# A change to a kernel

A Trainium2 kernel in Tile. Each change is traced through the code before it is run; then its result is given, and at the end why.

## The inputs

From the reference program:

~~~python
kernel_name = 'mk_conv_seq_d1_conv_nchw512_10f044'
def setup_inputs(seed: int = 0):
    np.random.seed(seed)
    _w = jnp.asarray
    def _rec_inputs():
        import jax
        import jax.numpy as jnp
        _gk = jax.random.key(seed)
        x = 7.22e-05 + 1 * jax.random.normal(jax.random.fold_in(_gk, 1), (16, 512, 32, 32), jnp.float32)
        return x
    x = _rec_inputs()
    def _L0_conv_setup():
        import jax, jax.numpy as jnp
        import numpy as np
        NUM_HEADS = 4
        NUM_GROUPS = 8
        EPS = 1e-05
        key = jax.random.key(seed)
        ks = jax.random.split(key, 4)
        b, c, h, w = (16, 512, 32, 32)
        x = jax.random.normal(ks[0], (b, c, h, w), dtype=jnp.float32)
        norm_gamma = jnp.ones((c,), dtype=jnp.float32)
        norm_beta = jnp.zeros((c,), dtype=jnp.float32)
        qkv_w = jax.random.normal(ks[1], (3 * c, c), dtype=jnp.float32) * c ** (-0.5)
        qkv_b = jnp.zeros((3 * c,), dtype=jnp.float32)
        proj_w = jax.random.normal(ks[2], (c, c), dtype=jnp.float32) * c ** (-0.5)
        proj_b = jnp.zeros((c,), dtype=jnp.float32)
        return {'x': x, 'norm_gamma': norm_gamma, 'norm_beta': norm_beta, 'qkv_w': qkv_w, 'qkv_b': qkv_b, 'proj_w': proj_w, 'proj_b': proj_b}
    _L0_conv_all = _L0_conv_setup()
    _L0_conv_in = {k: v for k, v in _L0_conv_all.items() if k in ('norm_gamma', 'norm_beta', 'qkv_w', 'qkv_b', 'proj_w', 'proj_b', )}
    del _L0_conv_all
    return {
        "x": x,
        "L0_conv_norm_gamma": _L0_conv_in["norm_gamma"],
        "L0_conv_norm_beta": _L0_conv_in["norm_beta"],
        "L0_conv_qkv_w": _L0_conv_in["qkv_w"],
        "L0_conv_qkv_b": _L0_conv_in["qkv_b"],
        "L0_conv_proj_w": _L0_conv_in["proj_w"],
        "L0_conv_proj_b": _L0_conv_in["proj_b"],
    }
~~~

## The kernel

This version passes the check below. Parts that the changes do not touch are left out, as marked.

~~~python
import heapq
import math
from contextlib import ExitStack, nullcontext
import concourse.bass as bass
import concourse.tile as tile
from concourse import mybir
from concourse.bass import ds, ts
from concourse.masks import make_identity
from concourse._compat import with_exitstack
F32 = mybir.dt.float32
F32R = mybir.dt.float32r
I32 = mybir.dt.int32
AF = mybir.ActivationFunctionType
ALU = mybir.AluOpType
AX = mybir.AxisListType
P = 128
HEADS = 4
GROUPS = 8
EPS = 1e-5
BLK = 32
HALF = 512
C12 = 4096.0
DOWN = 1.0 - 2.0**-13
UP = 1.0 + 1.0 / C12
SEED = -C12 / (C12 + 1.0)
LIMIT = 1e20
def plain(t):
    return t.bitcast(F32)
class Norm:
    def __init__(self, nc, gn, ps, avg, neghalf, gamma, beta, ncc, n, tags=("acc", "acc")):
        self.tags = tags
        self.nc, self.gn, self.ps, self.avg, self.neghalf = nc, gn, ps, avg, neghalf
        self.gamma, self.beta, self.ncc, self.n = gamma, beta, ncc, n
        self.pin = lambda ins: ins
    def chunk(self, mv, x, c):
        for step in self.chunk_steps(mv, x, c):
            step()
    def chunk_steps(self, mv, x, c):
        nc = self.nc
        st = self.gn.tile([P, self.n // HALF, 6], F32, tag="st", name="st")
        def half(h):
            return nc.vector.bn_stats(st[:, h, :], x[:, ts(h, HALF)])
        def whole():
            return nc.vector.bn_aggr(mv[:, c, :], st.rearrange("p h s -> p (h s)"))
        return [lambda h=h: half(h) for h in range(self.n // HALF)] + [whole]
    def group(self, mv, first=0):
        for step in self.group_steps(mv, first):
            step()
        return self.result
    def group_steps(self, mv, first=0, sign=1.0):
        nc, gn, k = self.nc, self.gn, mv.shape[1]
        t = {}
        def tile_(n):
            t[n] = gn.tile([P, k], F32, tag=n, name=n)
            return t[n]
        def bank(n):
            tag = self.tags[n == "pv"]
            t[n] = self.ps.tile([P, HALF], F32, tag=tag, name=n)[:, :k]
            return t[n]
        def scale():
            ins = nc.vector.tensor_mul(tile_("sc"), t["rstd"], self.gamma[:, first : first + k])
            self.result = t["mu"], t["sc"]
            return ins
        return [
            lambda: nc.tensor.matmul(bank("pm"), self.avg, mv[:, :, 0], start=True, stop=True),
            lambda: nc.vector.tensor_sub(tile_("d"), mv[:, :, 0], t["pm"]),
            lambda: nc.vector.tensor_mul(tile_("d2"), t["d"], t["d"]),
            lambda: nc.vector.tensor_add(tile_("vv"), t["d2"], mv[:, :, 1]),
            lambda: nc.vector.tensor_scalar_mul(tile_("mu"), t["pm"], sign),
            lambda: nc.tensor.matmul(bank("pv"), self.avg, t["vv"], start=True, stop=True),
            lambda: nc.vector.tensor_scalar_add(tile_("ve"), t["pv"], EPS),
            lambda: nc.gpsimd.tensor_tensor(
                tile_("rstd"), t["ve"], self.neghalf[:, :k], ALU.pow
            ),
            scale,
        ]
    def shift(self, mu, sc, first=0):
        nc, k = self.nc, mu.shape[1]
        t = self.gn.tile([P, k], F32, tag="t", name="t")
        self.pin(nc.vector.tensor_mul(t, mu, sc))
        sh = self.gn.tile([P, k], F32, tag="sh", name="sh")
        self.pin(nc.vector.tensor_sub(sh, self.beta[:, first : first + k], t))
        return sh
    def apply(self, xn, x, sc, sh, c, on_scalar):
        i = slice(c, c + 1)
        if on_scalar:
            return self.nc.scalar.activation(
                xn, x, AF.Identity, bias=sh[:, i], scale=sc[:, i]
            )
        return self.nc.vector.tensor_scalar(xn, x, sc[:, i], sh[:, i], ALU.mult, ALU.add)
# ... lines 91 to 103 left out
):
    nc = tc.nc
    B, C, N = x.shape
    NCC = C // P
    NH2 = N // HALF
    NB = N // P
    GC = C // GROUPS
    SCALE = 1.0 / math.sqrt(C // HEADS)
    assert C // HEADS == P and P % GC == 0 and GC % 32 == 0 and NCC == 4 and NH2 == 2
    dims = (B, C, N, NCC, NH2, NB, GC, SCALE)
    const = ctx.enter_context(tc.tile_pool(name="const", bufs=1))
    avg = const.tile([P, P], F32, name="avg")
    neghalf = const.tile([P, NCC], F32, name="neghalf")
    gamma_sb = const.tile([P, NCC], F32, name="gamma_sb")
    beta_sb = const.tile([P, NCC], F32, name="beta_sb")
    qkb_sb = const.tile([P, 2 * NCC], F32, name="qkb_sb")
    vb_sb = const.tile([P, NCC], F32, name="vb_sb")
    projb_sb = const.tile([P, NCC], F32, name="projb_sb")
    flag = const.tile([1, 1], I32, name="flag")
# ... lines 123 to 126 left out
    redo = nc.values_load(flag[0:1, 0:1], min_val=0, max_val=1,
                          skip_runtime_bounds_check_because="a comparison's result: 0 or 1")
    with tc.If(redo > 0, label="redo"):
        with ExitStack() as general:
            general_path(general, tc, x, sources, out, consts, dims)
class Job:
    def __init__(self, name, needs, first, second, finish, passes, whole=False):
        self.name, self.needs, self.whole = name, needs, whole
        self.first, self.second, self.finish = first, second, finish
        self.cost = 2 * (0.857 if whole else 3 * 0.227) * passes
WHOLE_COST, MAIN_COST, CROSS_COST = 2 * 0.857, 4 * 0.227, 2 * 0.227
PARTS = (0, 1)
FOLLOW = ((2, 3), (3, 4), (0, 5), (4, 6), (1, 7), (5, 8), (6, 9), (7, 10))
ORDER = ((1,), (6,), (7,), (5, 3), (4,), (2,))
FACTOR_A = {1: "a11", 2: "a12", 3: "s4", 4: "a22", 5: "s1", 6: "s2", 7: "s3"}
FACTOR_B = {1: "b11", 2: "b21", 3: "b22", 4: "t4", 5: "t1", 6: "t2", 7: "t3"}
SUMS_A = (("s1", "+", "a21", "a22"), ("s2", "-", "s1", "a11"), ("s3", "-", "a11", "a21"),
          ("s4", "-", "a12", "s2"))
SUMS_B = {"t1": ("b12", "b11"), "t2": ("b22", "t1"), "t3": ("b22", "b12"), "t4": ("t2", "b21")}
def fast_path(ctx, tc, x, sources, out, consts, flag, dims):
    nc = tc.nc
    B, C, N, NCC, NH2, NB, GC, SCALE = dims
    gamma, beta, qkv_wT, qk_b, v_b, proj_wT, proj_b = sources
    avg, neghalf, gamma_sb, beta_sb, qkb_sb, vb_sb, projb_sb = consts
    DRAM, PSUM = bass.MemoryType.DRAM, bass.MemoryType.PSUM
    KAPPA = SCALE * UP**3
    KC = NCC // 2
    PAIRS = NB // 2
    PRODUCTS = [p for some in ORDER for p in some]
    one = ctx.enter_context(tc.tile_pool(name="one", bufs=1))
    big = ctx.enter_context(tc.tile_pool(name="big", bufs=53))
    lpool = ctx.enter_context(tc.tile_pool(name="l", bufs=1))
    gn = ctx.enter_context(tc.tile_pool(name="gn", bufs=2))
    dpool = ctx.enter_context(tc.tile_pool(name="rows", bufs=4, space=DRAM))
    kept = ctx.enter_context(tc.tile_pool(name="kept", bufs=1, space=DRAM))
    ps = ctx.enter_context(tc.tile_pool(name="ps", bufs=3, space=PSUM))
    ps_o = ctx.enter_context(tc.tile_pool(name="ps_o", bufs=1, space=PSUM))
    latest = {}
    def pin(ins):
        latest[ins.ins.engine] = tc.keep_in_program_order(ins)
        return ins
    act, dve, pool, sp, pe = nc.scalar, nc.vector, nc.gpsimd, nc.sync, nc.tensor
    def title(*key):
        return "_".join(map(str, key))
    def whole_tile(name, dtype=F32):
        return big.tile([P, N], dtype, tag="big", name=name)
    def two_banks(name):
        return ps.tile([P, N], F32, tag="acc", name=name)
    done = set()
    def three(*key):
        return [whole_tile(title(*key, i), F32R) for i in range(3)]
    def part_steps(t, a, side, on_scalar, key):
        h, s, r = t
        hf, sf = plain(h), plain(s)
        def upper():
            if on_scalar:
                pin(act.mul(h, a(), DOWN))
            else:
                pin(dve.tensor_scalar_mul(h, a(), DOWN))
        def last():
            pin(dve.scalar_tensor_tensor(r, sf, -C12, hf, ALU.mult, ALU.add))
            done.add(key)
        if side == "x":
            return [upper, lambda: pin(dve.tensor_sub(s, a(), hf)), last]
# ... lines 191 to 194 left out
    def parts(key, a, side, on_scalar=False):
        t = three(*key)
        return t, part_steps(t, a, side, on_scalar, key)
    kept_w, wt, raw_w = {}, {}, {}
    for key in [("qk", p) for p in PRODUCTS] + [(k, i) for k in ("v", "proj") for i in range(2)]:
        for i in range(3):
            n = title("kept", *key, i)
            kept_w[key, i] = kept.tile([P, N], F32, tag=n, name=n)
    def new_w(b, key):
        wt[b, key] = three("w", b, *key)
    def load_w(b, key):
        t = wt[b, key] = [None] * 3
        for i in (1, 0, 2):
            t[i] = whole_tile(title("w", b, *key, i), F32R)
            pin(sp.dma_start(plain(t[i]), kept_w[key, i]))
        for k in range(2):
            done.add(("w", b, key, k))
    def load_raw(key, t):
        site, i = key
        raw_w[key] = t
        for k in range(2):
            m, u = 2 * i + k, t[:, ts(k, HALF)]
            if site == "v":
                pin(sp.dma_start(u, qkv_wT[ts(m, P), 2 * C : 3 * C]))
            else:
                pin(sp.dma_start(
                    u.rearrange("p (c n) -> p c n", c=NCC),
                    proj_wT.rearrange("(c p) n -> p c n", p=P)[:, :, ts(m, P)],
                ))
# ... lines 224 to 237 left out
    def factor_sums(g):
        def sum_(to, sign, i, j):
            f = dve.tensor_add if sign == "+" else dve.tensor_sub
            to, i, j = (raw_w[n][:, ts(g, HALF)] for n in (to, i, j))
            pin(f(to, i, j))
        return [lambda s=s: sum_(*s) for s in SUMS_A]
    def make_w(b, key, k, on_scalar=True):
        if (b, key) not in wt:
            new_w(b, key)
        w = [t[:, ts(k, HALF)] for t in wt[b, key]]
        source = raw_w[FACTOR_A[key[1]] if key[0] == "qk" else key][:, ts(k, HALF)]
        return part_steps(w, lambda: source, "w", on_scalar, ("w", b, key, k))
    def keep_w(b, key):
        for i in range(3):
            pin(pool.dma_start(kept_w[key, i], plain(wt[b, key][i])))
    raw_b, part_b, qkr, qp, kp, vs, vp, os_, op = {}, {}, {}, {}, {}, {}, {}, {}, {}
    def qk_job(b, p, g):
        key, name = ("qk", p), FACTOR_B[p]
        def a(k, c, w):
            return wt[b, key][k][:, ds(g * HALF + (w * KC + c) * P, P)]
        def moving(k, c):
            return part_b[b, name][k][:, ts(c, HALF)]
        def first():
            return [(w, a(1, c, w), moving(2, c)) for w in range(2) for c in range(KC)]
        def second():
            return [(w, a(k, c, w), moving(k // 2, c))
                    for w in range(2) for c in range(KC) for k in (0, 2)]
        def finish(banks):
            if p == PRODUCTS[0]:
                for w in range(2):
                    for h in (2 * g, 2 * g + 1):
                        qkr[b, w, h] = whole_tile(title("qk", b, w, h))
            for w in range(2):
                add(banks[:, ts(w, HALF)], w)
            done.add(("qk", b, p, g))
        def add(bank, w):
            c11, c12 = (qkr[b, w, 2 * g][:, ts(i, HALF)] for i in range(2))
            c21, c22 = (qkr[b, w, 2 * g + 1][:, ts(i, HALF)] for i in range(2))
            m = w * HEADS + 2 * g
            if p == 1:
                pin(act.activation(c11, bank, AF.Identity, bias=qkb2[:, m : m + 1]))
            elif p == 6:
                pin(dve.tensor_add(c12, bank, c11))
            elif p == 7:
                i = 2 * g + w
                pin(dve.scalar_tensor_tensor(
                    c21, bank, qkb_step[:, i : i + 1], c12, ALU.add, ALU.add
                ))
            elif p == 5:
                pin(dve.tensor_add(c22, bank, c21))
                pin(dve.tensor_add(c12, bank, c12))
            elif p == 3:
                pin(dve.tensor_add(c12, bank, c12))
            elif p == 4:
                pin(dve.tensor_sub(c21, c21, bank))
            else:
                pin(dve.tensor_add(c11, bank, c11))
        return Job(("qk", b, p, g), [("w", b, key, g), ("xp", b, name)], first, second, finish, KC)
    def whole_qk_job(b, w, h):
        m, g = w * HEADS + h, h // 2
        def weights(c):
            t = raw_w[f"a{h % 2 + 1}{c // KC + 1}"]
            return t[:, ds(g * HALF + (w * KC + c % KC) * P, P)]
        def second():
            return [(half, weights(c), x_of(b, c, half)) for half in range(NH2)
                    for c in range(NCC)]
        def finish(banks):
            qkr[b, w, h] = whole_tile(title("qk", b, w, h))
            pin(act.activation(qkr[b, w, h], banks, AF.Identity, bias=qkb2[:, m : m + 1],
                               scale=1.0 / UP))
            done.add(("qkw", b, w, h))
# ... lines 309 to 311 left out
    def load_again(b, m):
        again[b, m] = whole_tile(title("y", b, m))
        pin(pool.dma_start(again[b, m], x[b, ts(m, P), :]))
    def proj_job(b, m):
        key = ("proj", m // 2)
        def w(k, c):
            return wt[b + 1, key][k][:, ds(m % 2 * HALF + c * P, P)]
        def first():
            return [(i, w(1, c), op[b, c][2][:, ts(i, HALF)]) for i in range(2) for c in range(NCC)]
        def second():
            return [(i, w(k, c), op[b, c][k // 2][:, ts(i, HALF)])
                    for i in range(2) for c in range(NCC) for k in (0, 2)]
        def finish(banks):
            assert ("pb", m) in done
            t = again.pop((b, m))
            pin(dve.scalar_tensor_tensor(t, banks, pb2[:, m : m + 1], t, ALU.add, ALU.add))
            pin(pool.dma_start(out[b, ts(m, P), :], t))
        return Job(("proj", b, m), [("w", b + 1, key, m % 2)] + [("op", b, c) for c in range(NCC)],
                   first, second, finish, NCC)
    def v_job(b, pair):
        whole = b == 0
        def w(k, c):
            return wt[b, ("v", c // 2)][k][:, ts(c % 2, HALF)]
        half = pair // (PAIRS // 2)
        def block(c):
            return f"b{c // KC + 1}{half + 1}"
        def at_(c, i):
            return ds(c % KC * HALF + (2 * pair + i) % (NB // 2) * P, P)
        def first():
            return [(i, part_b[b, block(c)][2][:, at_(c, i)], w(1, c))
                    for i in range(2) for c in range(NCC)]
        def second():
            if whole:
                return [(i, raw_b[b, block(c)][:, at_(c, i)], raw_w["v", c // 2][:, ts(c % 2, HALF)])
                        for i in range(2) for c in range(NCC)]
            return [(i, part_b[b, block(c)][k // 2][:, at_(c, i)], w(k, c))
                    for i in range(2) for c in range(NCC) for k in (0, 2)]
        def finish(banks):
            vs[b, pair] = whole_tile(title("v", b, pair))
            scale = 1.0 if whole else UP
            pin(act.mul(vs[b, pair], banks, scale if 2 * pair in PARTS else scale / UP))
            done.add(("v", b, pair))
        needs = [("xn", b, c, half) for c in range(NCC)] if whole else [
            k for c in range(NCC) for k in (("w", b, ("v", c // 2), c % 2), ("xp", b, block(c)))]
        return Job(("v", b, pair), needs, first, second, finish, NCC, whole)
    def v_parts(b, pair):
        assert ("v", b, pair) in done
        vp[b, pair], steps = parts(("vp", b, pair), lambda: vs[b, pair], "w", True)
        return steps
    pt, pp, tot = {}, {}, {}
    def score_job(b, h, j):
        def finish(banks):
            pt[b, h, j] = whole_tile(title("p", b, h, j))
            pin(act.activation(pt[b, h, j], banks, AF.Exp, scale=KAPPA))
            done.add(("p", b, h, j))
        def first():
            return [(i, kp[b, h][1][:, ts(j, P)], qp[b, h][2][:, ts(i, HALF)]) for i in range(2)]
        def second():
            return [(i, kp[b, h][k][:, ts(j, P)], qp[b, h][k // 2][:, ts(i, HALF)])
                    for i in range(2) for k in (0, 2)]
        return Job(("att", b, h, j), [("qp", b, h), ("kp", b, h)], first, second, finish, 1)
    def p_parts(b, h, j):
        assert ("p", b, h, j) in done
        pp[b, h, j], steps = parts(("pp", b, h, j), lambda: pt[b, h, j], "x", True)
        return steps
    po, cross = {}, {}
    def v_of(b, h, j, k=None):
        t = vs[b, j // 2] if k is None else vp[b, j // 2][k]
        return t[:, ds(j % 2 * HALF + h * P, P)]
    def weighted_sum(b, h, j):
        head = [j for j, _ in FOLLOW]
        if j == head[0]:
            po[h] = ps_o.tile([P, N], F32, tag="o", name=title("po", b, h))
        if j in PARTS:
            assert ("pp", b, h, j) in done and ("vp", b, j // 2) in done, (b, h, j)
        for i in range(NH2):
            half = ts(i, HALF)
            if j in PARTS:
                for k in (0, 2):
                    pin(pe.matmul(po[h][:, half], v_of(b, h, j, k), pp[b, h, j][k // 2][:, half],
                                  start=False, stop=False, skip_group_check=True))
            else:
                pin(pe.matmul(po[h][:, half], v_of(b, h, j), pt[b, h, j][:, half],
                              start=(j == head[0]), stop=(j == head[-1]), skip_group_check=True))
            if j == head[-1]:
                if i == 0:
                    os_[b, h] = whole_tile(title("o", b, h))
                pin(act.copy(os_[b, h][:, half], po[h][:, half]))
        if j == head[-1]:
            t = cross[b, h] = two_banks(title("cross", b, h))
            for i in range(NH2):
                for n, j in enumerate(PARTS):
                    pin(pe.matmul(t[:, ts(i, HALF)], v_of(b, h, j, 1),
                                  pp[b, h, j][2][:, ts(i, HALF)], start=(n == 0),
                                  stop=(n == len(PARTS) - 1), skip_group_check=True))
            done.add(("po", b, h))
    def join(b, h):
        assert ("po", b, h) in done
        o = os_[b, h]
        pin(dve.scalar_tensor_tensor(o, cross.pop((b, h)), SEED, o, ALU.mult, ALU.add))
        done.add(("o_", b, h))
    def by_transfers(b, h):
        return b < B - 1 or h < HEADS - 2
    def running_sum(b, h, j):
        t = pt[b, h, j]
        assert all(("pp", b, h, i) in done for i in PARTS), (b, h, j)
        if by_transfers(b, h):
            pin(pool.dma_start(pt[b, h, j % 2], t, accum_op=ALU.add))
            return
        if j == 2:
            tot[b, h] = pt[b, h, 0]
            pin(dve.tensor_add(tot[b, h], pt[b, h, 0], pt[b, h, 1]))
        pin(dve.tensor_add(tot[b, h], tot[b, h], t))
        if j == NB - 1 and (b, h) != (B - 1, HEADS - 1):
            denominators(b, h)
    def sum_of_two(b, h):
        tot[b, h] = pt[b, h, 0]
        pin(dve.tensor_add(tot[b, h], pt[b, h, 0], pt[b, h, 1]))
        denominators(b, h)
    spans = one.tile([BLK, B * HEADS], F32, name="spans")
    rinv = {}
    def sums_over_keys(b, h):
        turned = whole_tile(f"tt_{b}_{h}")
        pin(dve.transpose(turned, tot.pop((b, h))))
        part = lpool.tile([P, N // BLK], F32, tag="part", name=f"part_{b}_{h}")
        pin(dve.tensor_reduce(part, turned.rearrange("p (c m) -> p c m", m=BLK), AX.X, ALU.add))
        l = lpool.tile([BLK, 4, BLK], F32, tag="l", name=f"l_{b}_{h}")
        pin(dve.tensor_add(l[:, 0, :], part[ts(0, BLK), :], part[ts(1, BLK), :]))
        pin(dve.tensor_add(l[:, 1, :], part[ts(2, BLK), :], part[ts(3, BLK), :]))
        pin(dve.tensor_add(l[:, 2, :], l[:, 0, :], l[:, 1, :]))
        return l
    def span(b, h, l, r):
        worst = lpool.tile([BLK, BLK], F32, tag="worst", name=f"worst_{b}_{h}")
        i = b * HEADS + h
        pin(dve.scalar_tensor_tensor(
            worst, l, 1.0, r, ALU.mult, ALU.max, accum_out=spans[:, i : i + 1]
        ))
    def denominators(b, h):
        l = sums_over_keys(b, h)
        pin(dve.transpose(l[:, 3, :], l[:, 2, :]))
        r = lpool.tile([BLK, BLK], F32, tag="r", bufs=2, name=f"r_{b}_{h}")
        pin(dve.reciprocal(r, l[:, 3, :]))
        row = dpool.tile([1, N], F32, tag="row", name=f"row_{b}_{h}")
        pin(pool.dma_start(row.rearrange("o (c i) -> (o c) i", i=BLK), r))
        span(b, h, l[:, 3, :], r)
        rinv[b, h] = whole_tile(f"rinv_{b}_{h}")
        pin(pool.dma_start(rinv[b, h], row.to_broadcast((P, N))))
    def divide(b, h):
        o = os_[b, h]
        assert ("o_", b, h) in done
        pin(dve.scalar_tensor_tensor(o, o, UP * UP, rinv.pop((b, h)), ALU.mult, ALU.mult))
        done.add(("o", b, h))
    norm = {}
    def x_of(b, c, half):
        return raw_b[b, f"b{c // KC + 1}{half + 1}"][:, ts(c % KC, HALF)]
    def load_x(b, c, half, eng=None):
        name = f"b{c // KC + 1}{half + 1}"
        if (b, name) not in raw_b:
            raw_b[b, name] = whole_tile(f"x_{b}_{name}")
        pin((eng or pool).dma_start(x_of(b, c, half), x[b, ts(c, P), ts(half, HALF)]))
    def chunk_steps(b, c):
        if c == 0:
            norm[b] = gn.tile([P, NCC, 2], F32, tag="mv", name=f"mv_{b}")
        mv = norm[b]
        st = gn.tile([P, NH2, 6], F32, tag="st", name=f"st_{b}_{c}")
        def half(i):
            pin(dve.bn_stats(st[:, i, :], x_of(b, c, i)))
        def both():
            pin(dve.bn_aggr(mv[:, c, :], st.rearrange("p h s -> p (h s)")))
        return [lambda i=i: half(i) for i in range(NH2)] + [both]
    def group_steps(b, k=None):
        k = k or slice(0, NCC)
        n = k.stop - k.start
        t = {}
        def small(name):
            t[name] = gn.tile([P, n], F32, tag=f"{name}{n}", name=f"{name}_{b}_{k.start}")
            return t[name]
        def bank(name, columns):
            if name == "pm":
                t["p"] = two_banks(title("group", b, k.start))
            i = 0 if name == "pm" else HALF
            t[name] = t["p"][:, i : i + n]
            pin(pe.matmul(t[name], avg, columns, start=True, stop=True))
        def about():
            mv = norm[b]
            pin(dve.tensor_sub(small("d"), mv[:, k, 0], t["pm"]))
            pin(dve.tensor_mul(small("d2"), t["d"], t["d"]))
            pin(dve.tensor_add(small("vv"), t["d2"], mv[:, k, 1]))
            pin(dve.tensor_copy(small("mu"), t["pm"]))
        def root():
            pin(dve.tensor_scalar_add(small("ve"), t["pv"], EPS))
            pin(pool.tensor_tensor(small("rstd"), t["ve"], neghalf[:, :n], ALU.pow))
        def scale():
            pin(dve.tensor_mul(small("sc"), t["rstd"], gamma_sb[:, k]))
            pin(dve.tensor_mul(small("t"), t["mu"], t["sc"]))
            pin(dve.tensor_sub(small("sh"), beta_sb[:, k], t["t"]))
            for c in range(n):
                norm[b, k.start + c] = t["sc"][:, c : c + 1], t["sh"][:, c : c + 1]
        return [
            lambda: bank("pm", norm[b][:, k, 0]), about, lambda: bank("pv", t["vv"]), root, scale,
        ]
    def normalise(b, c, half, on_scalar=False):
        sc, sh = norm[b, c]
        t = x_of(b, c, half)
        if on_scalar:
            pin(act.activation(t, t, AF.Identity, bias=sh, scale=sc))
        else:
            pin(dve.tensor_scalar(t, t, sc, sh, ALU.mult, ALU.add))
        done.add(("xn", b, c, half))
    def x_sum(b, name):
        i, j = (raw_b[b, k] for k in SUMS_B[name])
        raw_b[b, name] = whole_tile(f"x_{b}_{name}")
        pin(dve.tensor_sub(raw_b[b, name], i, j))
    def x_parts(b, name, on_scalar=False):
        if name[0] == "b":
            row, half = int(name[1]) - 1, int(name[2]) - 1
            assert all(("xn", b, KC * row + c, half) in done for c in range(KC))
        part_b[b, name], steps = parts(("xp", b, name), lambda: raw_b[b, name], "x", on_scalar)
        return steps
    def qk_parts(b, h, on_scalar=False):
        if b == 0 and h < 2:
            assert all(("qkw", b, w, h) in done for w in range(2)), (b, h)
        else:
            assert all(("qk", b, p, h // 2) in done for p in PRODUCTS), (b, h)
        qp[b, h], first = parts(("qp", b, h), lambda: qkr[b, 0, h], "x", on_scalar)
        kp[b, h], second = parts(("kp", b, h), lambda: qkr[b, 1, h], "w", on_scalar)
        return [s for two in zip(first, second) for s in two]
    def o_parts(b, h, on_scalar=False):
        assert ("o", b, h) in done
        op[b, h], steps = parts(("op", b, h), lambda: os_[b, h], "x", on_scalar)
        return steps
# ... lines 543 to 547 left out
        for some in ORDER:
# ... lines 549 to 571 left out
    begins, now, summed = [], 0.0, {}
    for job in jobs:
# ... lines 574 to 582 left out
    needed = {n: begins[max(0, i - 1)] for i, n in enumerate(names)}
    tasks, count = [], [0]
    def at(time, step):
        count[0] += 1
        heapq.heappush(tasks, (time, count[0], step))
    def spread(a, z, steps):
        for i, s in enumerate(steps):
            at(a + (z - a) * i / len(steps), s)
    def lazily(make_steps, n, *args):
        held = []
        def step(i):
            if i == 0:
                held.extend(make_steps(*args))
                assert len(held) == n, (len(held), n)
            held[i]()
        return [lambda i=i: step(i) for i in range(n)]
    def run_tasks(until):
        while tasks and tasks[0][0] <= until:
            heapq.heappop(tasks)[2]()
    def head(b, h):
        if h < HEADS:
            return start["att", b, h, 0]
        return start["v", b + 1, 0] if b + 1 < B else begins[-1]
    FETCH = 9.0
    for n in names:
        kind, b, *rest = n
        due = needed[n] - FETCH
        if kind == "v" and b and rest[0] == 0:
            for c in range(2):
                key = ("v", c)
                if b == 1:
                    at(due - 30 + 8 * c, lambda key=key: load_raw(key, whole_tile(title("raw", *key))))
                    for k in range(2):
                        u = due - 21 + 8 * c + 4 * k
                        spread(u, u + 3, lazily(make_w, 3, 1, key, k))
                    at(due - 12 + 8 * c, lambda key=key: keep_w(1, key))
                else:
                    at(due - 2 + c, lambda b=b, key=key: load_w(b, key))
        elif kind == "qk" and b and rest[1] == 0:
            at(due, lambda b=b, p=rest[0]: load_w(b, ("qk", p)))
        elif kind == "proj" and rest[0] % 2 == 0:
            key = ("proj", rest[0] // 2)
            if b == 0:
                at(due - 14, lambda key=key: load_raw(key, whole_tile(title("raw", *key))))
                for k in range(2):
                    at(due - 1, lambda m=rest[0] + k: projection_bias(m))
                    spread(due + 3 * k, due + 2 + 3 * k, lazily(make_w, 3, 1, key, k))
                at(due + 6, lambda key=key: keep_w(1, key))
            else:
                at(due, lambda b=b, key=key: load_w(b + 1, key))
    at(-60, lambda: [load_raw(("v", c), whole_tile(f"raw0_{c}")) for c in range(2)])
    at(-50, lambda: load_factors(0))
    at(0, lambda: load_factors(1))
    first_qk = start["qk", 0, PRODUCTS[0], 1]
    need_sum = {6: ("t1", "t2"), 7: ("t3",), 4: ("t4",)}
    steps, late = [], []
    for i, p in enumerate(PRODUCTS):
        to = steps if i < 5 else late
        to += [lambda n=n: x_sum(0, n) for n in need_sum.get(p, ())]
        to += lazily(x_parts, 3, 0, FACTOR_B[p], True)
        if i == 1:
            to += factor_sums(1)
        to += lazily(make_w, 3, 0, ("qk", p), 1)
    spread(11.0, 48.0, steps)
    spread(first_qk, first_qk + 8, late)
    steps = factor_sums(0)
    for p in PRODUCTS:
        steps += lazily(make_w, 3, 0, ("qk", p), 0)
        steps.append(lambda p=p: keep_w(0, ("qk", p)))
    spread(30.0, 48.0, steps[:16])
    spread(60.0, head(0, 0) + 4, steps[16:])
    last_x = {}
    def last_loads():
        t = raw_w["last"] = whole_tile("last_w")[:, :C]
        pin(sp.dma_start(t, proj_wT[ts(HEADS - 1, P), :]))
        for m in range(NCC):
            last_x[m] = whole_tile(f"last_x_{m}")
            pin(pool.dma_start(last_x[m], x[B - 1, ts(m, P), :]))
    for b in range(B):
        t = [head(b, h) for h in range(HEADS + 1)]
        if b + 1 < B:
            for c in range(NCC):
                for half in range(NH2):
                    at(t[0] + 6 + c, lambda c=c, b=b, half=half: load_x(b + 1, c, half))
                spread(t[0] + 15 + 3 * c, t[0] + 18 + 3 * c, lazily(chunk_steps, 3, b + 1, c))
            for i, s in enumerate(lazily(group_steps, 5, b + 1)):
                at(t[1] + 13 + 2.5 * i, s)
            spread(t[2] + 2, t[2] + 9, [lambda b=b, c=c, half=half: normalise(b + 1, c, half)
                                        for c in range(NCC) for half in range(NH2)])
            spread(t[2] + 10, t[3] + 20, [
                s for n in ("b11", "b21", "b12", "b22") for s in lazily(x_parts, 3, b + 1, n, True)
            ])
            a = t[4]
            steps = []
            for n in (("t1", "t2"), ("t3",)):
                steps += [lambda b=b, n=i: x_sum(b + 1, n) for i in n]
                steps += lazily(x_parts, 3, b + 1, n[-1], True)
            spread(a - 4, a + 15, steps + lazily(x_parts, 3, b + 1, "t1", True))
            z = start["qk", b + 1, 7, 0]
            spread(z, z + 6, [lambda b=b: x_sum(b + 1, "t4")] + lazily(x_parts, 3, b + 1, "t4", True))
        if b == 0:
            z = first_qk
            spread(z + 8, z + 18, lazily(qk_parts, 6, b, 0, True))
            spread(t[0] + 4, t[0] + 16, lazily(qk_parts, 6, b, 1, True))
        else:
            z = start["qk", b, PRODUCTS[-1], 1]
            spread(z + 0.5, z + 6.5, lazily(qk_parts, 6, b, 0, True))
            spread(z + 12, z + 26, lazily(qk_parts, 6, b, 1, True))
        for h in range(2, HEADS):
            spread(t[h - 2] + 10, t[h - 1] + 4, lazily(qk_parts, 6, b, h))
        spread(t[0] + 1, t[0] + 5, lazily(v_parts, 3, b, 0))
        for h in range(HEADS):
            for j in range(NB):
                u = start["att", b, h, j]
                if j in PARTS:
                    spread(u + 3.0, u + 7.5, lazily(p_parts, 3, b, h, j))
                else:
                    at(u + 5.0, lambda b=b, h=h, j=j: running_sum(b, h, j))
            if (b, h) == (B - 1, HEADS - 1):
                continue
            at(summed[b, h] + 2.0, lambda b=b, h=h: join(b, h))
            z = t[h + 1]
            if by_transfers(b, h):
                at(z + 10, lambda b=b, h=h: sum_of_two(b, h))
            at(z + (27 if by_transfers(b, h) else 14), lambda b=b, h=h: divide(b, h))
        if b == B - 1:
            a = t[HEADS - 1]
            for h in range(HEADS - 1):
                spread(a + 2 + 4 * h if h < 2 else a + 15, a + 5 + 4 * h if h < 2 else a + 19,
                       lazily(o_parts, 3, b, h, True))
            at(a - 30, last_loads)
            for m in range(2):
                at(a, lambda m=m: load_w(B, ("proj", m)))
        else:
            a = start["qk", b + 1, PRODUCTS[1], 1]
            z = start["proj", b, 0] - 6
            for h in range(HEADS):
                u = a + (z - a) * h / HEADS
                spread(u, u + (z - a) / HEADS, lazily(o_parts, 3, b, h, True))
            for m in range(NCC):
                at(start["proj", b, m] - 7, lambda b=b, m=m: load_again(b, m))
    pb2 = one.tile([P, NCC], F32, name="pb2")
    def projection_bias(m):
        a = two_banks(f"pb_{m}")[:, :1]
        for c in range(NCC):
            pin(pe.matmul(a, raw_w["proj", m // 2][:, ds(m % 2 * HALF + c * P, P)],
                          vb_sb[:, c : c + 1], start=(c == 0), stop=(c == NCC - 1)))
        pin(dve.tensor_add(pb2[:, m : m + 1], a, projb_sb[:, m : m + 1]))
        done.add(("pb", m))
    qkb2 = one.tile([P, 2 * NCC], F32, name="qkb2")
    qkb_step = one.tile([P, NCC], F32, name="qkb_step")
    def qk_biases():
        pin(dve.tensor_scalar_mul(qkb2, qkb_sb, 1.0 / UP))
        for pair in range(NCC):
            m = pair % 2 * HEADS + pair // 2 * 2
            pin(dve.tensor_sub(
                qkb_step[:, pair : pair + 1], qkb2[:, m + 1 : m + 2], qkb2[:, m : m + 1]
            ))
    at(3.0, qk_biases)
    primer = one.tile([BLK, 1], F32, name="primer")
    ones = one.tile([BLK, 1], F32, name="ones")
    pin(pool.memset(ones, 1.0))
    for c in range(NCC):
        for half in range(NH2):
            load_x(0, c, half, (sp, act)[half])
    for t, src in ((gamma_sb, gamma), (beta_sb, beta), (qkb_sb, qk_b), (vb_sb, v_b),
                   (projb_sb, proj_b)):
        pin(pool.dma_start(t, src))
    pin(act.activation(primer, ones, AF.Exp))
    pin(dve.memset(avg, 0.0))
    for g in range(P // GC):
        pin(dve.memset(avg[ts(g, GC), ts(g, GC)], 1.0 / GC))
    pin(dve.memset(neghalf, -0.5))
    run_tasks(-5.0)
    first_v = jobs[: PAIRS // 2]
    for job in first_v:
        job.banks = two_banks(f"first_{job.name[2]}")
    stats = [chunk_steps(0, c) for c in range(NCC)]
    groups = [group_steps(0, slice(c, c + 1)) for c in range(NCC)]
    def values(c, blocks):
        for j in blocks:
            job, i = first_v[j // 2], j % 2
            _, w, m = job.second()[i * NCC + c]
            pin(pe.matmul(job.banks[:, ts(i, HALF)], w, m, start=(c == 0), stop=(c == NCC - 1)))
    def warm(n):
        for _ in range(n):
            pin(pe.matmul(idle, avg, avg, start=True, stop=True))
    idle = ps_o.tile([P, N], F32, tag="o", name="idle")[:, :P]
    warm(14)
    for s in stats[0]:
        s()
    nothing = lambda: None
    for c in range(NCC):
        more = stats[c + 1] if c + 1 < NCC else [nothing] * 3
        steps = groups[c]
        if c < 2:
            fill = [lambda: warm(3 * c), lambda: warm(2 + 5 * c)]
        else:
            fill = [lambda j=j: values(c - 2, [j]) for j in range(2)]
        fill[0]()
# ... lines 783 to 791 left out
        for half in range(NH2):
# ... lines 793 to 796 left out
    values(NCC - 1, range(4))
    for job in first_v:
        job.finish(job.banks)
    def ready(job):
        missing = [k for k in job.needs if k not in done]
        assert not missing, (job.name, missing)
    def emit(job, products, begin, end):
        last = {i: n for n, (i, _, _) in enumerate(products)}
        seen = set()
        for n, (i, w, m) in enumerate(products):
            pin(pe.matmul(job.banks[:, ts(i, HALF)], w, m, start=begin and i not in seen,
                          stop=end and last[i] == n, skip_group_check=True))
            seen.add(i)
    def emit_first(job):
        job.banks = two_banks(title("acc", *job.name))
        if not job.whole:
            ready(job)
            emit(job, job.first(), True, True)
            pin(act.mul(job.banks, job.banks, SEED))
    def emit_second(job):
        ready(job)
        emit(job, job.second(), job.whole, True)
        job.finish(job.banks)
    emitted = len(first_v)
    run_tasks(begins[emitted])
    for n, job in enumerate(jobs):
# ... lines 823 to 831 left out
    b = B - 1
    h = HEADS - 1
    run_tasks(begins[-1] + 6)
    assert not tasks
    last_w = raw_w["last"]
    join(b, h)
    l = sums_over_keys(b, h)
    every = lpool.tile([P, BLK], F32, tag="part", name="every")
    pin(dve.reciprocal(every[:BLK], l[:, 2, :]))
    for q in range(1, P // BLK):
        pin(dve.tensor_copy(every[ts(q, BLK)], every[:BLK]))
    inv = whole_tile("rinv_last")
    for half in range(NH2):
        i, k = ts(half, HALF), HALF // BLK
# ... lines 846 to 848 left out
        pin(dve.scalar_tensor_tensor(
            os_[b, h][:, i], os_[b, h][:, i], UP, inv[:, i], ALU.mult, ALU.mult
        ))
    span(b, h, l[:, 2, :], every[:BLK])
    total = lpool.tile([BLK, BLK], F32, tag="total", name="total")
    row = lpool.tile([BLK, BLK], F32, tag="total_row", name="total_row")
    all_ = gn.tile([1, 1], F32, tag="fine", name="fine")
    pin(dve.memset(total, 0.0))
    pin(dve.tensor_reduce(total[:, :1], spans, AX.X, ALU.add))
    pin(dve.transpose(row, total))
    pin(dve.tensor_reduce(all_, row[:1], AX.X, ALU.add))
    pin(dve.tensor_scalar(flag, all_, LIMIT, 0.0, ALU.is_le, ALU.is_equal))
    banks = {}
    def last_w_of(m, k, c):
        return wt[B, ("proj", m // 2)][k][:, ds(m % 2 * HALF + c * P, P)]
    def last_first(m):
        if m < NCC - 1:
            a = banks[m] = two_banks(f"last_{m}")
        else:
            a = banks[m] = ps_o.tile([P, N], F32, tag="o", name=f"last_{m}")
        for half in range(NH2):
            for c in range(h):
                pin(pe.matmul(a[:, ts(half, HALF)], last_w_of(m, 1, c),
                              op[b, c][2][:, ts(half, HALF)], start=(c == 0), stop=(c == h - 1),
                              skip_group_check=True))
        pin(act.mul(a, a, SEED))
    def last_second(m):
        for half in range(NH2):
            for c in range(h):
                for k in (0, 2):
                    pin(pe.matmul(banks[m][:, ts(half, HALF)], last_w_of(m, k, c),
                                  op[b, c][k // 2][:, ts(half, HALF)], start=False, stop=False,
                                  skip_group_check=True))
# ... lines 882 to 886 left out
    for i, (m, half) in enumerate((m, half) for m in range(NCC) for half in range(NH2)):
        a, k = banks[m][:, ts(half, HALF)], ts(half, HALF)
        pin(pe.matmul(a, last_w[:, ts(m, P)], os_[b, h][:, k], start=False, stop=True,
                      skip_group_check=True))
        t = last_x[m][:, k]
        pin(dve.scalar_tensor_tensor(t, a, pb2[:, m : m + 1], t, ALU.add, ALU.add))
        pin((sp, act)[i % 2].dma_start(out[b, ts(m, P), k], t))
    for engine, ins in list(latest.items()):
        with tc.issue_after(ins.ins):
            tc.mark_branch_hint_location("redo", hint="LikelyTaken", engines=[engine])
def general_path(ctx, tc, x, sources, out, consts, dims):
    nc = tc.nc
    B, C, N, NCC, NH2, NB, GC, SCALE = dims
    qkv_wT, proj_wT = sources[2], sources[5]
    avg, neghalf, gamma_sb, beta_sb, qkb_sb, vb_sb, projb_sb = consts
    pool = ctx.enter_context(tc.tile_pool(name="g_one", bufs=1))
    work = ctx.enter_context(tc.tile_pool(name="g_two", bufs=2))
    rows = ctx.enter_context(tc.tile_pool(name="g_rows", bufs=NB))
    ps_s = ctx.enter_context(tc.tile_pool(name="g_ps_s", bufs=1, space=bass.MemoryType.PSUM))
    ps_t = ctx.enter_context(tc.tile_pool(name="g_ps_t", bufs=2, space=bass.MemoryType.PSUM))
    ps_a = ctx.enter_context(tc.tile_pool(name="g_ps_a", bufs=2, space=bass.MemoryType.PSUM))
    ident = pool.tile([P, P], F32, name="ident")
    make_identity(nc, ident)
    wqkv = [pool.tile([P, 3 * C], F32, name=f"gw_{c}") for c in range(NCC)]
    wproj = [pool.tile([P, C], F32, name=f"gwp_{c}") for c in range(NCC)]
# ... lines 912 to 915 left out
    def product(lhs, rhs):
        acc = ps_a.tile([P, HALF], F32, tag="acc", name="g_acc")
        for c in range(NCC):
            nc.tensor.matmul(acc, lhs(c), rhs(c), start=(c == 0), stop=(c == NCC - 1))
        return acc
    with tc.For_i(0, B, 1) as b:
        xs = [pool.tile([P, N], F32, name=f"gx_{c}") for c in range(NCC)]
        xn = [pool.tile([P, N], F32, name=f"gxn_{c}") for c in range(NCC)]
        vs = [pool.tile([P, C], F32, name=f"gv_{j}") for j in range(NB)]
        q = [pool.tile([P, N], F32, name=f"gq_{w}") for w in range(2)]
        o = [pool.tile([P, N], F32, name=f"go_{h}") for h in range(HEADS)]
        mv = work.tile([P, NCC, 2], F32, tag="mv", name="g_mv")
# ... lines 928 to 937 left out
        for h in range(HEADS):
# ... lines 939 to 947 left out
            l = work.tile([P, NB], F32, tag="l", name="g_l")
            ps = []
            for pair in range(NB // 2):
                s = ps_s.tile([P, 2, N], F32, tag="s", name="g_s")
# ... lines 952 to 957 left out
                nmax = work.tile([P, 2], F32, tag="nmax", name="g_nmax")
                nc.vector.tensor_reduce(nmax, s, AX.X, ALU.max, negate=True)
                nc.scalar.mul(nmax, nmax, SCALE)
                for i in range(2):
                    p = rows.tile([P, N], F32, tag="p", name="g_p")
# ... lines 963 to 967 left out
            rinv = work.tile([P, NB], F32, tag="rinv", name="g_rinv")
            nc.vector.reciprocal(rinv, l)
            for qb, p in enumerate(ps):
                nc.scalar.activation(p, p, AF.Identity, scale=rinv[:, qb : qb + 1])
                pT = work.tile([P, NB, P], F32, tag="pT", name="g_pT")
                for g in range(NB // 4):
                    t = ps_t.tile([P, 4, P], F32, tag="t", name="g_t")
# ... lines 975 to 977 left out
                acc = ps_a.tile([P, HALF], F32, tag="acc", name="g_po")
# ... lines 979 to 986 left out
        for i in range(NCC):
            for half in range(NH2):
                acc = product(lambda c: wproj[c][:, ts(i, P)], lambda c: o[c][:, ts(half, HALF)])
                y = work.tile([P, HALF], F32, tag="y", name="g_y")
# ... lines 991 to 995 left out
def kernel(**inputs):
# ... lines 997 to 999 left out
    def a(name):
        return np.asarray(inputs[name])
    def columns(v):
        return np.ascontiguousarray(v.reshape(-1, 128).T)
# ... lines 1004 to 1019 left out
    args = [
        nc.dram_tensor(f"in_{n}", v.shape, mybir.dt.from_np(v.dtype), kind="ExternalInput").ap()
        for n, v in arrays.items()
    ]
    args.append(nc.dram_tensor("out_y", (b, c, h * w), F32, kind="ExternalOutput").ap())
# ... lines 1025 to 1029 left out
~~~

## The check

Each version is built for the chip and then run in the instruction-level simulator with its race detector on. The run must end, and the outputs must be finite and agree with the reference within bounds. A version can fail by a data race, a semaphore race, a deadlock, NaN or inf, wrong values, a read of memory that it has not written, or a refusal by the build. The simulator fills memory that was never written with NaN and refuses most reads of bytes that still belong to an earlier tile. Tile gives a tile its slot at its first write; tiles of one tag take their slots in the order in which the code first writes them, while other ready work may be reordered; a deadlock over slots is found when the kernel is built.

## Change 1, to the kernel above

~~~diff
--- before.py
+++ after.py
@@ -159,8 +159,7 @@
     gn = ctx.enter_context(tc.tile_pool(name="gn", bufs=2))
     dpool = ctx.enter_context(tc.tile_pool(name="rows", bufs=4, space=DRAM))
     kept = ctx.enter_context(tc.tile_pool(name="kept", bufs=1, space=DRAM))
-    ps = ctx.enter_context(tc.tile_pool(name="ps", bufs=3, space=PSUM))
-    ps_o = ctx.enter_context(tc.tile_pool(name="ps_o", bufs=1, space=PSUM))
+    ps = ctx.enter_context(tc.tile_pool(name="ps", bufs=1, space=PSUM))
     latest = {}
     def pin(ins):
         latest[ins.ins.engine] = tc.keep_in_program_order(ins)
@@ -170,8 +169,19 @@
         return "_".join(map(str, key))
     def whole_tile(name, dtype=F32):
         return big.tile([P, N], dtype, tag="big", name=name)
-    def two_banks(name):
-        return ps.tile([P, N], F32, tag="acc", name=name)
+    pairs_, held = [0, 1, 2], []
+    def two_banks(name, which=None):
+        if which is None:
+            which = next(i for i in pairs_ if i not in held)
+        if which < 3:
+            pairs_.remove(which)
+            pairs_.append(which)
+        return ps.tile([P, N], F32, tag=f"pair{which}", name=name)
+    def hold_banks(name):
+        assert not held
+        t = two_banks(name)
+        held.append(pairs_[-1])
+        return t
     done = set()
     def three(*key):
         return [whole_tile(title(*key, i), F32R) for i in range(3)]
@@ -381,7 +391,7 @@
     def weighted_sum(b, h, j):
         head = [j for j, _ in FOLLOW]
         if j == head[0]:
-            po[h] = ps_o.tile([P, N], F32, tag="o", name=title("po", b, h))
+            po[h] = two_banks(title("po", b, h), 3)
         if j in PARTS:
             assert ("pp", b, h, j) in done and ("vp", b, j // 2) in done, (b, h, j)
         for i in range(NH2):
@@ -393,12 +403,10 @@
             else:
                 pin(pe.matmul(po[h][:, half], v_of(b, h, j), pt[b, h, j][:, half],
                               start=(j == head[0]), stop=(j == head[-1]), skip_group_check=True))
-            if j == head[-1]:
-                if i == 0:
-                    os_[b, h] = whole_tile(title("o", b, h))
-                pin(act.copy(os_[b, h][:, half], po[h][:, half]))
         if j == head[-1]:
-            t = cross[b, h] = two_banks(title("cross", b, h))
+            os_[b, h] = whole_tile(title("o", b, h))
+            pin(act.copy(os_[b, h], po[h]))
+            t = cross[b, h] = hold_banks(title("cross", b, h))
             for i in range(NH2):
                 for n, j in enumerate(PARTS):
                     pin(pe.matmul(t[:, ts(i, HALF)], v_of(b, h, j, 1),
@@ -409,12 +417,13 @@
         assert ("po", b, h) in done
         o = os_[b, h]
         pin(dve.scalar_tensor_tensor(o, cross.pop((b, h)), SEED, o, ALU.mult, ALU.add))
+        held.clear()
         done.add(("o_", b, h))
     def by_transfers(b, h):
-        return b < B - 1 or h < HEADS - 2
+        return b < B - 1 or h < 1
     def running_sum(b, h, j):
         t = pt[b, h, j]
-        assert all(("pp", b, h, i) in done for i in PARTS), (b, h, j)
+        assert j % 2 not in PARTS or ("pp", b, h, j % 2) in done, (b, h, j)
         if by_transfers(b, h):
             pin(pool.dma_start(pt[b, h, j % 2], t, accum_op=ALU.add))
             return
@@ -488,7 +497,7 @@
             return t[name]
         def bank(name, columns):
             if name == "pm":
-                t["p"] = two_banks(title("group", b, k.start))
+                t["p"] = hold_banks(title("group", b, k.start))
             i = 0 if name == "pm" else HALF
             t[name] = t["p"][:, i : i + n]
             pin(pe.matmul(t[name], avg, columns, start=True, stop=True))
@@ -500,6 +509,7 @@
             pin(dve.tensor_copy(small("mu"), t["pm"]))
         def root():
             pin(dve.tensor_scalar_add(small("ve"), t["pv"], EPS))
+            held.clear()
             pin(pool.tensor_tensor(small("rstd"), t["ve"], neghalf[:, :n], ALU.pow))
         def scale():
             pin(dve.tensor_mul(small("sc"), t["rstd"], gamma_sb[:, k]))
@@ -624,8 +634,8 @@
             key = ("proj", rest[0] // 2)
             if b == 0:
                 at(due - 14, lambda key=key: load_raw(key, whole_tile(title("raw", *key))))
+                at(due - 1, lambda i=key[1]: projection_bias(i))
                 for k in range(2):
-                    at(due - 1, lambda m=rest[0] + k: projection_bias(m))
                     spread(due + 3 * k, due + 2 + 3 * k, lazily(make_w, 3, 1, key, k))
                 at(due + 6, lambda key=key: keep_w(1, key))
             else:
@@ -695,16 +705,16 @@
             for j in range(NB):
                 u = start["att", b, h, j]
                 if j in PARTS:
-                    spread(u + 3.0, u + 7.5, lazily(p_parts, 3, b, h, j))
+                    spread(u + 3.0, u + 6.0, lazily(p_parts, 3, b, h, j))
                 else:
-                    at(u + 5.0, lambda b=b, h=h, j=j: running_sum(b, h, j))
+                    at(u + 3.4, lambda b=b, h=h, j=j: running_sum(b, h, j))
             if (b, h) == (B - 1, HEADS - 1):
                 continue
-            at(summed[b, h] + 2.0, lambda b=b, h=h: join(b, h))
+            at(summed[b, h] + 0.3, lambda b=b, h=h: join(b, h))
             z = t[h + 1]
             if by_transfers(b, h):
-                at(z + 10, lambda b=b, h=h: sum_of_two(b, h))
-            at(z + (27 if by_transfers(b, h) else 14), lambda b=b, h=h: divide(b, h))
+                at(z + 13, lambda b=b, h=h: sum_of_two(b, h))
+            at(z + (30 if by_transfers(b, h) else 14), lambda b=b, h=h: divide(b, h))
         if b == B - 1:
             a = t[HEADS - 1]
             for h in range(HEADS - 1):
@@ -722,13 +732,15 @@
             for m in range(NCC):
                 at(start["proj", b, m] - 7, lambda b=b, m=m: load_again(b, m))
     pb2 = one.tile([P, NCC], F32, name="pb2")
-    def projection_bias(m):
-        a = two_banks(f"pb_{m}")[:, :1]
-        for c in range(NCC):
-            pin(pe.matmul(a, raw_w["proj", m // 2][:, ds(m % 2 * HALF + c * P, P)],
-                          vb_sb[:, c : c + 1], start=(c == 0), stop=(c == NCC - 1)))
-        pin(dve.tensor_add(pb2[:, m : m + 1], a, projb_sb[:, m : m + 1]))
-        done.add(("pb", m))
+    def projection_bias(pair):
+        banks = two_banks(f"pb_{pair}")
+        for k in range(2):
+            m, a = 2 * pair + k, banks[:, k * HALF : k * HALF + 1]
+            for c in range(NCC):
+                pin(pe.matmul(a, raw_w["proj", pair][:, ds(k * HALF + c * P, P)],
+                              vb_sb[:, c : c + 1], start=(c == 0), stop=(c == NCC - 1)))
+            pin(dve.tensor_add(pb2[:, m : m + 1], a, projb_sb[:, m : m + 1]))
+            done.add(("pb", m))
     qkb2 = one.tile([P, 2 * NCC], F32, name="qkb2")
     qkb_step = one.tile([P, NCC], F32, name="qkb_step")
     def qk_biases():
@@ -756,7 +768,7 @@
     run_tasks(-5.0)
     first_v = jobs[: PAIRS // 2]
     for job in first_v:
-        job.banks = two_banks(f"first_{job.name[2]}")
+        job.banks = two_banks(f"first_{job.name[2]}", job.name[2])
     stats = [chunk_steps(0, c) for c in range(NCC)]
     groups = [group_steps(0, slice(c, c + 1)) for c in range(NCC)]
     def values(c, blocks):
@@ -767,7 +779,7 @@
     def warm(n):
         for _ in range(n):
             pin(pe.matmul(idle, avg, avg, start=True, stop=True))
-    idle = ps_o.tile([P, N], F32, tag="o", name="idle")[:, :P]
+    idle = two_banks("idle", 3)[:, :P]
     warm(14)
     for s in stats[0]:
         s()
@@ -862,10 +874,7 @@
     def last_w_of(m, k, c):
         return wt[B, ("proj", m // 2)][k][:, ds(m % 2 * HALF + c * P, P)]
     def last_first(m):
-        if m < NCC - 1:
-            a = banks[m] = two_banks(f"last_{m}")
-        else:
-            a = banks[m] = ps_o.tile([P, N], F32, tag="o", name=f"last_{m}")
+        a = banks[m] = two_banks(f"last_{m}", (0, 1, 3, 2)[m])
         for half in range(NH2):
             for c in range(h):
                 pin(pe.matmul(a[:, ts(half, HALF)], last_w_of(m, 1, c),
~~~

### Trace

1. Hunks in the diff's order.
 - Pools: `ps` goes from `bufs=3` to `bufs=1`; `ps_o` is gone.
 - `two_banks` gets tags `pair0` to `pair3` and a rotation `pairs_`; `hold_banks` and `held` are new.
 - `weighted_sum`: `po[h]` sits on pair 3, one `act.copy` replaces two half copies, and `cross` comes from `hold_banks`.
 - `join` clears `held`; `by_transfers` narrows to `h < 1` in the last batch; `running_sum` has a weaker assertion.
 - `group_steps`: `hold_banks` at "pm", `held.clear()` in `root`.
 - `projection_bias` takes a pair, one call for two m.
 - Times: `p_parts` ends at u+6.0, `running_sum` at u+3.4, `join` at +0.3, `sum_of_two` at +13, `divide` at +30.
 - `first_v` is on pairs 0 and 1, `idle` on pair 3, `last_first` on (0, 1, 3, 2).

2. PSUM space. A `[P, N]` fp32 tile with N = 1024 is 4 KiB, two banks. Four tags with one buffer each make 8 banks of 2 KiB, 16 KiB per partition, which is what the Trainium skill's PSUM page gives. Before it was 3·2 + 1·2 = 8 as well. It fits exactly.

3. Start of the run, by hand. `pairs_` = [0,1,2]. `first_0` with `which=0` gives [1,2,0]; `first_1` gives [2,0,1]. No write has happened. `idle` is on pair 3 and leaves the list alone. Group 0 takes pair 2 ([0,1,2], held [2]) and `root` clears it. Group 1 takes pair 0, which is the pair of `first_0`. Does it collide? Slots go at first write. At c < 2 the fill is `warm`, so group 1 writes pair 0 first, and its last read is `tensor_scalar_add(small("ve"), t["pv"], EPS)`. At c = 2 `fill[0]` calls `values(0, [0])`, job 0, pair 0: its first write waits for that DVE read, which is already in the stream. Group 2 takes pair 1 ([2,0,1]), group 3 takes pair 2.

4. Could `first_1` be written between group 2's "pm" and "pv"? That would be a cycle on PE order. The fills shown at c = 2 are blocks 0 and 1, `first_v[j // 2]` with j//2 = 0, so pair 0 only. Blocks 2 and 3 are issued in lines left out (783 to 796). The printed fills avoid the cycle; the place of blocks 2 and 3 stays open.

5. Rotation in the main loop. Can `two_banks` hand out a pair whose job is still open? Suppose job n is on A, job n+1 on B, and C is idle, so order is [C,A,B]. A hold takes C: [A,B,C], held [C]. After `emit_second(n)`, job n+2 takes A: [B,C,A]; then job n+3 takes B. After release C comes first again. The invariant holds for two open jobs and one extra. It would break with two extras inside one job's window: the second would get A while A's closing matmuls are later in PE order. The old three-slot pool tolerated that by reusing C.

6. So, which extras fall close together? The old `projection_bias` made two at the same time `due - 1`; the new one is called once per pair, with `rest[0] % 2 == 0`, so two calls are tied to projection jobs two apart. Cross of head 0: FOLLOW ends with `(7, 10)`, the next head's job 2. Job costs are about 1.36 + 1.71 for jobs 0 and 1, so job 2 runs from about t[1]+6.1 to t[1]+10.1. The group's "pm" is at t[1]+13, after job 3 has begun. Separate windows.

7. Can `assert not held` fire? Group: "pm" at t[1]+13, `root` at t[1]+20.5. Next cross is near t[2]+10, with a head about 24 long. Cross to cross is a head apart, and `join` follows 0.3 after `summed`. Could `join` come before its cross is issued, tripping `assert ("po", b, h) in done`? `summed` is computed in left-out lines; if it is the end of the job that carries the cross, the offset 0.3 puts the join at a later job's task run. The initial groups each pass through `root` before the next "pm". No firing on the printed lines.

8. `weighted_sum`. The two halves of j = 2 start with `start=True` on separate banks, PARTS use start=False, j = 7 stops. The copy now reads both banks after all matmuls of j = 7. ScalarE may read PSUM, and other lines already read `banks` of `[P, N]`. The next `po` on pair 3 waits for this copy.

9. `projection_bias`: `banks[:, 0:1]` and `banks[:, 512:513]` are in different banks, so the second `start=True` clears no bits of the first (the Trainium skill's PSUM page: the zero region is one whole bank). `proj_job.finish` asserts `("pb", m)`; both are added.

10. `running_sum`. At j = 2 the assertion asks only for pp 0. On the transfer branch the target is `pt[b, h, 0]`; both its readers, `upper` and the `tensor_sub`, are issued before `last` adds the key, so Tile orders the accumulate after them. At j = 3 pp 1 is asked. On the DVE branch j = 2 writes `pt 0` and only reads `pt 1`, so pp 1's unfinished split is harmless. Is the assertion met? `p_parts` steps fall at u+3, +4, +5; u2+3.4 is at least u0+6.1, since a score job costs at least 1.36. Likewise for j = 3. Does `pt[b,h,j]` exist at u+3.4? `p_parts` already relied on u+3.0.

11. Accumulating DMAs into one target: j = 2, 4, 6 each read and rewrite pt 0. The Trainium skill's DMA page warns that such accumulates lose updates when not separated by a semaphore; Tile sees each as a write of the same tile and waits.

12. Last batch, h = 1 now uses DVE. `running_sum` at j = 7 calls `denominators(b, 1)`, `sum_of_two` is not scheduled, and `divide` is at t[2]+14, after the join near t[2]+10. `o_parts(b, 1)` is at t[3]+6. For h = 0, `divide` at t[1]+30 precedes t[3]+2. For other batches h = 3 divides at t[4]+30; its `o_parts` start at a + 3/4(z−a), where a follows four v jobs of 5.45 and about three qk jobs of 2.72, near 30 plus the trailing sums. Later than 30.

13. `big`, 53 slots. pt 0 and pt 1 live 3 longer per transfer head, `rinv` only moves by 3, other `pt` tiles can drop their sum sooner. The total cannot be formed because job order is left out. The risk is a slot cycle at build.

14. End. `join` runs before `last_first`; pairs 0, 1, 3, 2 are four distinct tags, so all four accumulators coexist. Pair 3's reader is the last `act.copy`, the cross pair's is the join; both are issued earlier.

15. Weighing. No printed line yields a fault. The riskiest new access is group 1 on pair 0 ahead of `first_0`; it closes with `fill = [lambda: warm(3 * c), ...]` at c < 2, which keeps `values` off pair 0 until that group's `root`. What remains is a deadlock, through blocks 2 and 3 on pair 1 or the 53 slots. A pass is forecast.

Verdict before the run: it passes the check (chance of passing: 80 in 100).

### Result

The version passed the check.

## Why change 1 passed

A near version deadlocked:

~~~text
DeadlockException: Deadlock detected!
Tile acc_qk_1_4_1_1825 (needed by I-1826, InstMatmult from kernel.py::817) is waiting for a slot of tag 'pair0' of pool 'ps' (bufs=1); all of that tag's slots are held by acc_qk_1_4_0_1785.
If the tiles on a line above must be live at the same time, raise bufs= for their tag or give some of them another tag.
  line 1032, in kernel: with tile.TileContext(nc) as tc:
~~~

From that version to this one:

~~~diff
--- before.py
+++ after.py
@@ -635,6 +635,6 @@
             if b == 0:
                 at(due - 14, lambda key=key: load_raw(key, whole_tile(title("raw", *key))))
+                at(due - 1, lambda i=key[1]: projection_bias(i))
                 for k in range(2):
-                    at(due - 1, lambda m=rest[0] + k: projection_bias(m))
                     spread(due + 3 * k, due + 2 + 3 * k, lazily(make_w, 3, 1, key, k))
                 at(due + 6, lambda key=key: keep_w(1, key))
@@ -733,11 +733,13 @@
                 at(start["proj", b, m] - 7, lambda b=b, m=m: load_again(b, m))
     pb2 = one.tile([P, NCC], F32, name="pb2")
-    def projection_bias(m):
-        a = two_banks(f"pb_{m}")[:, :1]
-        for c in range(NCC):
-            pin(pe.matmul(a, raw_w["proj", m // 2][:, ds(m % 2 * HALF + c * P, P)],
-                          vb_sb[:, c : c + 1], start=(c == 0), stop=(c == NCC - 1)))
-        pin(dve.tensor_add(pb2[:, m : m + 1], a, projb_sb[:, m : m + 1]))
-        done.add(("pb", m))
+    def projection_bias(pair):
+        banks = two_banks(f"pb_{pair}")
+        for k in range(2):
+            m, a = 2 * pair + k, banks[:, k * HALF : k * HALF + 1]
+            for c in range(NCC):
+                pin(pe.matmul(a, raw_w["proj", pair][:, ds(k * HALF + c * P, P)],
+                              vb_sb[:, c : c + 1], start=(c == 0), stop=(c == NCC - 1)))
+            pin(dve.tensor_add(pb2[:, m : m + 1], a, projb_sb[:, m : m + 1]))
+            done.add(("pb", m))
     qkb2 = one.tile([P, 2 * NCC], F32, name="qkb2")
     qkb_step = one.tile([P, NCC], F32, name="qkb_step")
~~~

The change could most easily break in the rotation. `two_banks` now fixes a pair when the tile is made, by `which = next(i for i in pairs_ if i not in held)`, and each pair has one slot. Two accumulators can be open at once. One extra allocation between their first passes still leaves the next job a pair that is not in use; two extras carry the rotation round to the pair just given to the previous job.

The near version did this: `at(due - 1, lambda m=rest[0] + k: projection_bias(m))` ran twice at one time, and each call took `two_banks(f"pb_{m}")`. The message fits: `acc_qk_1_4_1_1825` waits for 'pair0', held by `acc_qk_1_4_0_1785`, so consecutive jobs got one pair. PE order likely puts the later job's first matmul ahead of the earlier job's closing ones (the emission loop is partly left out).

In the passing version `banks = two_banks(f"pb_{pair}")` is one allocation for both biases. The slices at columns 0 and 512 lie in separate banks, so by the PSUM page one `start=True` does not clear the other's bits. The old `bufs=3` tag bound no tile to a named pair. The deciding rule comes from the code and the message.

On a chip. No chip run of this version is shown, and a pass in the simulator leaves that open.

The trace in hindsight. The forecast was right. Steps 5 and 6 decided it: two extras break the rotation, and the new call makes one per pair. Step 5 is false in one detail: "the second would get A while A's closing matmuls are later". In the near run the waiting tile was the next job's, `acc_qk_1_4_1_1825`, on the pair of the job directly before it; no `pb_` tile is named as waiting. Step 15 named group 1 on pair 0 as riskiest, while the tested risk was the one in step 6. The pass settles the doubts on blocks 2 and 3 (step 4), `summed` (step 7) and the 53 slots (step 13). Steps 3, 4, 5, 7, 12 and 13 rested partly on left-out lines: the fill loop, the emission loop and the job order.

To carry over. When a shared PSUM tag is replaced by single-slot tags chosen in rotation, count every allocation made between two successive accumulators, helper tiles included, and check that the next one cannot land on a pair whose closing matmuls come later in PE order.
